# A change to a kernel

A Trainium2 kernel in raw Bass. Each change is traced through the code before it is run; then its result is given, and at the end why.

## The inputs

From the reference program:

~~~python
kernel_name = 'mk_decoder_postln_d1_seqx_r2_d645f7'
~~~

The reference program's inputs, by name, type and shape:

~~~text
x: float32 [32, 100, 512]
ctx_1024: float32 [32, 722, 512]
L0_attn_Wq: float32 [512, 512]
L0_attn_Wk: float32 [512, 512]
L0_attn_Wv: float32 [512, 512]
L0_attn_Wo: float32 [512, 512]
L0_attn_bo: float32 [512]
L0_attn_w: float32 [16]
L0_attn_v: float32 [16]
L0_xattn_Wq: float32 [512, 512]
L0_xattn_bq: float32 [512]
L0_xattn_Wk: float32 [512, 512]
L0_xattn_bk: float32 [512]
L0_xattn_Wv: float32 [512, 512]
L0_xattn_bv: float32 [512]
L0_xattn_Wo: float32 [512, 512]
L0_xattn_bo: float32 [512]
L0_ffn_w_gate: int32 [1536, 512]
L0_ffn_w_up: int32 [1536, 512]
L0_ffn_w_down: int32 [512, 1536]
~~~

## The kernel

This version passes the check below. Parts that the changes do not touch are left out, as marked.

~~~python
from contextlib import ExitStack
import math
import concourse.bass as bass
from concourse import mybir
B, T, S, D, H = 32, 100, 722, 512, 16
HD = D // H
F = 1536
P = 128
KD = D // P
KF = F // P
N = B * T
GT = 640
NG = N // GT
TT = GT // P
HALF = GT // 2
# ... lines 16 to 35 left out
def wait_apart(eng, sem, value, passed):
    wait(eng, sem, value)
    eng.sem_inc(passed, 1)
# ... lines 39 to 50 left out
class Split:
    def __init__(self, sb, name, shape):
        self.parts = [sb(name + "_high", shape, F32R), sb(name + "_low", shape, F32R)]
    def __getitem__(self, part):
        return self.parts[part]
def split_weights(raws, targets, staging, sem_loaded, sem_high, sem_low, present=0):
# ... lines 57 to 59 left out
    def load(sp, which=every):
        for n in which:
            wait(sp, sem_high, KD * (n - 1))
            wait(sp, sem_low, KD * (n - 1))
            sp.dma_start(staging[n % 2], raws[n]).then_inc(sem_loaded[n % 2], 16)
    def high(act, which=every, chunks=range(KD)):
        for n in which:
            for k in chunks:
                wait(act, sem_loaded[n % 2], loaded(n))
                act.activation(targets[n][0][:, k, :], staging[n % 2][:, k, :], ACT.Copy).then_inc(sem_high, 1)
    def low(dve, which=every, chunks=range(KD)):
        for n in which:
            for k in chunks:
                wait(dve, sem_high, KD * n + k + 1)
                wait(dve, sem_loaded[n % 2], loaded(n))
                dve.tensor_tensor(targets[n][1][:, k, :], staging[n % 2][:, k, :],
# ... lines 76 to 82 stand in the diff
    TOTAL = NG * UNITS
    BEFORE = 11
    V_RING = 3
    V_UNIT = (8, 9, 18, 19, 20)
    HH = H // 2
# ... lines 88 to 92 left out
    with ExitStack() as ctx, ExitStack() as of_attention, ExitStack() as of_units, ExitStack() as of_outputs:
        def sb(name, shape, dt=F32):
            return of_attention.enter_context(nc.sbuf_tensor("A_" + name, shape, dt))
        def right(held, name, shape, dt=F32):
            return held.enter_context(nc.sbuf_tensor(name, shape, dt, side="right"))
        def unit_sb(name, shape, dt=F32):
            return right(of_units, "A_" + name, shape, dt)
        def out_sb(name, shape, dt=F32):
            return right(of_outputs, "C_" + name, shape, dt)
        def psum(name):
            return ctx.enter_context(nc.psum_tensor("A_" + name, [P, 512], F32))
        staging = [right(ctx, f"wstage{i}", [P, KD, D]) for i in range(2)]
        ident = cross_w("ident", [P, P], F32)
        minus_half = cross_w("minus_half", [P, 1], F32)
        largest = cross_w("biggest1", [P, 1], F32), cross_w("biggest_all", [P, 1], F32), cross_w("inexact", [P, 1], I32)
        W = [Split(unit_sb, n, [P, KD, D]) for n in ("wq", "wk", "wv")]
# ... lines 109 to 119 left out
        vs = [sb(f"v{i}", [T, D]) for i in range(3)]
# ... lines 121 to 124 left out
        neg_max = sb("neg_max", [T, 2, H])
        rowsum, inv = sb("rowsum", [T, 2, HH]), sb("inv", [T, 2, HH])
# ... lines 127 to 131 left out
        first_loaded = [sem("A_first_loaded0"), sem("A_first_loaded1")]
# ... lines 133 to 137 left out
        next_loaded, consts = sem("A_next_loaded"), sem("A_consts")
# ... lines 139 to 157 left out
        def slot(s, i):
            first, last = units_before(s), units_before(s + 1)
# ... lines 160 to 168 left out
        bo_b, bq_c = out_sb("bo_b", [P, D]), out_sb("bq_c", [P, KD])
        oraw, os = out_sb("oraw", [P, KD, GT]), Split(out_sb, "o", [P, KD, GT])
        xb = out_sb("xb", [P, TT, D])
        r = [out_sb(f"r{i}", [P, D]) for i in range(2)]
        stats = [out_sb(f"stats{i}", [P, 6]) for i in range(2)]
        mv = [out_sb(f"mv{i}", [P, 2]) for i in range(2)]
        var_eps = [out_sb(f"var_eps{i}", [P, 1]) for i in range(2)]
        rstd = [out_sb(f"rstd{i}", [P, 1]) for i in range(2)]
        x1 = out_sb("x1", [P, TT, D])
        x1s = Split(out_sb, "x1s", [P, KD, GT])
        qo = out_sb("qo", [P, KD, GT])
        ints = [out_sb(f"ints{j}", [P, F], I32) for j in range(3)]
        piece_max = out_sb("piece_max", [P, 3])
# ... lines 182 to 187 stand in the diff
        w_loaded_c = [sem("C_w_loaded0"), sem("C_w_loaded1")]
        w_high_c, w_low_c = sem("C_w_high"), sem("C_w_low")
        o_loaded = sem("C_o_loaded")
        o_high, o_low = sem("C_o_high"), sem("C_o_low")
        xb_loaded, xb_done = sem("C_x_loaded"), sem("C_xb_done")
        y_done, r_done, stat_done, mv_done, eps_done = (sem("C_" + n) for n in
                                                        ("y_done", "r_done", "stat_done", "mv_done", "eps_done"))
        rstd_done, x1_done, x1_stored = sem("C_rstd_done"), sem("C_x1_done"), sem("C_x1_stored")
        tx_done, th_done, tl_done = sem("C_t_done"), sem("C_th_done"), sem("C_tl_done")
        q_done, qf_done = sem("C_q_done"), sem("C_qf_done")
        q_stored = sem("C_q_stored")
        int_loaded, int_max = [sem(f"C_int_loaded{j}") for j in range(3)], sem("C_int_max")
        biggest_done = sem("C_biggest_done")
        assert KD <= NG - 1
        with nc.Block() as block:
            c_load, c_high, c_low = split_weights([r.rearrange("(k p) n -> p k n", p=P) for r in raws], norm_w + cross,
                                                  [t[:, :, :] for t in staging], w_loaded_c, w_high_c, w_low_c, present=2)
            @block.sync
            def _(sp):
                x_cols = xT.rearrange("(k p) t -> p k t", p=P)
                tiled = [d.rearrange("(m p) t -> p m t", p=P) for d in (q_d, k_d, o_d)]
                def load_x(g):
# ... lines 210 to 212 left out
                    sp.dma_start(xraw[:, :, :], x_cols[:, :, col(g * GT, GT)]).then_inc(x_loaded, 16)
# ... lines 214 to 302 left out
                for s in range(B + 3):
# ... lines 304 to 317 left out
                    if s == LAST_UNITS + 1:
                        sp.wait_ge(unit_done, TOTAL)
                        for which in range(2):
                            for h in range(2):
                                sp.wait_ge(qk_stored[which][h], 16 * NG)
                        for i in range(V_RING):
                            sp.wait_ge(v_stored[i], 16 * ((TT * NG - i + V_RING - 1) // V_RING))
                        sp.sem_inc(a_freed, 1)
# ... lines 326 to 345 left out
                sp.sem_inc(b_freed, 1)
# ... lines 347 to 349 left out
                for g in range(NG - 1):
                    if g + 2 < NG:
                        load_x1(g + 2)
                    store(g + 1)
                    if g + 3 < NG:
                        load_o(g + 3)
# ... lines 356 to 364 stand in the diff
                pool.memset(ident[:, :], 0.0).then_inc(consts, 1)
                pool.wait_ge(consts, 2)
                pool.affine_select(out=ident[:, :], in_=ident[:, :], compare_op=ALU.not_equal, fill=1.0,
                                   base=0, pattern=[[-1, P]], channel_multiplier=1).then_inc(consts, 1)
                def split_x(g, k):
# ... lines 370 to 374 left out
                    pool.tensor_tensor(xs[g % 2][1][:, k, :], xraw[:, k, :], xs[g % 2][0][:, k, :].bitcast(F32),
                                       ALU.subtract).then_inc(x_low, 1)
# ... lines 377 to 390 left out
                def add_bias(g, i):
                    if i == 0:
                        pool.wait_ge(xb_loaded, 16 * (g + TT))
                    pool.tensor_tensor(xb[:, i, :], xb[:, i, :], bo_b[:, :], ALU.add).then_inc(xb_done, 1)
                pool.memset(minus_half[:, :], -0.5).then_inc(consts, 1)
                second = slice(HALF, GT)
                pool.wait_ge(first_loaded[1], 16)
# ... lines 398 to 400 left out
                pool.tensor_tensor(xs[0][1][:, :, second], xraw[:, :, second], xs[0][0][:, :, second].bitcast(F32),
                                   ALU.subtract).then_inc(x_low, 1)
# ... lines 403 to 414 left out
                for s in range(1, B + 2):
# ... lines 416 to 420 left out
                    for g in range(2, NG):
# ... lines 422 to 425 left out
                for g in range(NG):
                    add_bias(g, 0)
                    add_bias(g, 1)
                    for i in range(TT):
                        n = TT * g + i
                        pool.wait_ge(eps_done, n + 1)
                        wait(pool, x1_done, n - 1)
                        pool.tensor_tensor(rstd[n % 2][:, :], var_eps[n % 2][:, :], minus_half[:, :], ALU.pow)\
# ... lines 434 to 439 stand in the diff
                    if n == 0:
                        act.wait_ge(wq_loaded[k], 16)
                        tile = slice(k * P, (k + 1) * P)
                        act.activation(W[0][0][:, :, tile], staging[0][:, :, tile], ACT.Copy).then_inc(w_high, 1)
                        return
                    raw = (staging[1], wv_raw)[n - 1]
                    act.wait_ge(w_loaded[n], 16)
                    act.activation(W[n][0][:, k, :], raw[:, k, :], ACT.Copy).then_inc(w_high, 1)
# ... lines 448 to 454 left out
                def take_unit(u):
                    g, r = divmod(u, UNITS)
                    act.wait_ge(unit_done, u + 1)
                    if r in V_UNIT:
                        n = TT * g + V_UNIT.index(r)
                        wait(act, v_stored[n % V_RING], 16 * (n // V_RING))
                        act.activation(v_out[n % V_RING][:, :], ps_u[u % 3][:, 0:D], ACT.Copy).then_inc(unit_out, 1)
# ... lines 462 to 465 left out
                    act.activation(qk_out[which][h][:, m, :], ps_u[u % 3][:, 0:HALF], ACT.Copy).then_inc(unit_out, 1)
                def exps(b, half):
                    act.wait_ge(max_done, 2 * b + half + 1)
                    wait(act, inv_done, 2 * (b - 1) + half + 1)
                    for i in range(HH):
                        h = HH * half + i
                        head = e[b % 2][0:T, h, 0:T]
                        act.activation(head, head, ACT.Exp, bias=neg_max[:, b % 2, h:h + 1],
                                       accum_out=rowsum[:, half, i:i + 1]).then_inc(exp_done, 1)
                def take_result(b):
                    act.wait_ge(pv_done, b + 1)
                    wait(act, o_stored[b % 2], 16 * (b // 2))
                    act.activation(oo[b % 2][:, :, :], ps_o[:, :].rearrange("p (m t) -> p m t", m=QUADS)[:, :, 0:T],
                                   ACT.Copy).then_inc(o_done, 1)
# ... lines 480 to 491 left out
                for k in range(KD):
                    act.activation(xs[0][0][:, k, 0:HALF], xraw[:, k, 0:HALF], ACT.Copy).then_inc(first_high, 1)
# ... lines 494 to 503 left out
                for s in range(B + 3):
# ... lines 505 to 521 left out
                    if s == B + 1:
                        c_high(act, [1])
                for i in range(TT):
                    high_o(1, i)
                for g in range(NG):
                    for i in range(TT):
                        high_x1(g, i)
                    if g + 2 < NG:
                        for i in range(TT):
                            high_o(g + 2, i)
                    if g == 0:
# ... lines 533 to 538 stand in the diff
                    for k in range(KD):
                        dve.wait_ge(w_high, KD * n + k + 1)
                        if n == 0:
                            dve.wait_ge(wq_loaded[k], 16)
                            tile = slice(k * P, (k + 1) * P)
                            dve.tensor_tensor(W[0][1][:, :, tile], staging[0][:, :, tile],
                                              W[0][0][:, :, tile].bitcast(F32), ALU.subtract).then_inc(w_low, 1)
                            continue
                        raw = (staging[1], wv_raw)[n - 1]
                        dve.wait_ge(w_loaded[n], 16)
                        dve.tensor_tensor(W[n][1][:, k, :], raw[:, k, :], W[n][0][:, k, :].bitcast(F32),
                                          ALU.subtract).then_inc(w_low, 1)
                def table_arguments(m):
                    if m == 0:
                        dve.wait_ge(rows_loaded, 32)
                        dve.wait_ge(consts, 1)
# ... lines 555 to 709 left out
            def _(pe):
# ... lines 711 to 767 left out
                def project_q(g):
                    pe.wait_ge(tl_done, TT * (g + 1))
                    for u in range(QU):
                        n, m, h = QU * g + u, u // 2, u % 2
                        wait(pe, qf_done, n - 3)
                        products(pe, ps_q[u % 4][:, 0:HALF], SPLIT, KD,
                                 lambda a, k: norm_w[1][a][:, k, m * P:(m + 1) * P],
                                 lambda b, k: x1s[b][:, k, h * HALF:(h + 1) * HALF]).then_inc(q_done, 1)
                def between(s, i):
                    if s == B + 1 and i > 1:
                        if i == 2:
                            pe.wait_ge(w_low_c, KD)
# ... lines 780 to 786 left out
                pe.wait_ge(consts, 3)
# ... lines 788 to 803 left out
                for g in range(NG):
                    for i in range(TT):
                        transpose_x1(g, i)
                        if g + 1 < NG:
                            project_o(g + 1, i)
# ... lines 809 to 815 stand in the diff
    PARTS = 3
    PART = -(-S // PARTS)
    BANK_HALF = 256
    HALVES = ((0, 362), (362, S))
# ... lines 820 to 823 left out
    RUN = ST * 32
# ... lines 825 to 832 left out
    SLOTS = 4
    RESULT_AT = {1: QUADS * B - 2, 5: QUADS * B - 1}
    TURNED_FREE = {5: QUADS * B - 2, 16: QUADS * B - 1}
# ... lines 836 to 842 stand in the diff
        class Region:
            def __init__(self, start, end):
                self.at, self.end = start, end
            def __call__(self, name, shape, dt=F32):
                held = nc.alloc_sbuf_tensor_at(name, shape, dt, offset=self.at)
# ... lines 848 to 859 stand in the diff
        qraw = rest("D_qraw", [P, QUADS, T])
        qs = rest("D_queries", [P, QUADS, BLOCKS, 32])
        vs = [rest("D_values0", [P, ST, D]), None]
        e = [rest(f"D_e{i}", [P, 2, ST * P]) for i in range(2)]
        turned = [rest(f"D_turned{i}", [P, BLOCKS, 4, RUN]) for i in range(2)]
# ... lines 865 to 901 stand in the diff
        of_head = ps_s[:, :].rearrange("p (h a c) -> p h a c", h=4, a=PARTS)
        def psum(name):
            return ctx.enter_context(nc.psum_tensor(name, [P, 512], F32))
        ps_t = [psum(f"E_ps_t{i}") for i in range(2)]
        ps_g, ps_u = [psum(f"E_ps_g{i}") for i in range(2)], [psum(f"E_ps_u{i}") for i in range(2)]
        with ExitStack() as of_attention:
            ps_p = [of_attention.enter_context(nc.psum_tensor(f"D_ps_p{i}", [P, 512], F32)) for i in range(2)]
# ... lines 909 to 915 stand in the diff
        s_done, max_done, exp_done = sem("D_s_done"), sem("D_max_done"), sem("D_exp_done")
        left_bank = sem("D_left_bank")
        inv_done, turn_done = sem("D_inv_done"), sem("D_turn_done")
# ... lines 919 to 924 left out
        def moved_count(quad):
            return 16 * BLOCKS * BLOCKS * (quad // QUADS + 1)
        def moved_sem(quad):
            return moved[quad % QUADS]
# ... lines 929 to 943 left out
        turn, unit_count, before = {}, {}, []
# ... lines 945 to 975 left out
        y_done, t_done, th_done, tl_done = (sem("E_" + n) for n in ("y_done", "t_done", "th_done", "tl_done"))
        gu_done, silu_done, h_done, hh_done, hl_done = (sem("E_" + n) for n in
                                                        ("gu_done", "silu_done", "h_done", "hh_done", "hl_done"))
        d_done = sem("E_d_done")
        sum_done = {n: sem("E_sum_" + n) for n in "ab"}
        stat_done = {n: sem("E_stat_" + n) for n in "ab"}
        mv_done = {n: sem("E_mv_" + n) for n in "ab"}
        eps_done = {n: sem("E_eps_" + n) for n in "ab"}
        rstd_done = {n: sem("E_rstd_" + n) for n in "ab"}
        normed = {n: sem("E_norm_" + n) for n in "ab"}
# ... lines 986 to 989 left out
        def groups(eng, body):
            body(0)
            with eng.Fori(1, NG - 1) as g:
# ... lines 993 to 995 left out
        def piece(n):
            if n < 2 * KD:
                return (w_gate, w_up)[n % 2].rearrange("(k p) n -> p k n", p=P)[:, :, n // 2 * FC:(n // 2 + 1) * FC]
            k = (n - 2 * KD) * (KF // KD)
            return w_down[k * P:(k + KF // KD) * P, :].rearrange("(a p) n -> p a n", p=P)
        def split_before(g):
            return KD + TT * (g - 1) if isinstance(g, int) else g * TT + (KD - TT)
        def x1_rows(g, i):
            return (x1b[i % 2] if later(g) else first_x1[i])[:, :]
# ... lines 1005 to 1013 stand in the diff
                o_rows = o_d.rearrange("(m p) t -> p m t", p=P)
                q_rows = cq_d.rearrange("(m p) t -> p m t", p=P)
                def load_ctx(b, k):
                    wait(sp, c_low, KD * b + k - 1)
                    sp.dma_start(craw[k % 2][:, :], c_rows[b, :, k, :]).then_inc(c_loaded[k % 2], 16)
# ... lines 1019 to 1024 left out
                def move(quad):
                    sp.wait_ge(turn_done, 4 * quad + 4)
                    wait(sp, pv_done, quad - 1)
                    for d in range(1, BLOCKS):
                        for a in (0, 2, 1, 3):
                            j = (a + d) % BLOCKS
                            sp.dma_start(pT[quad % 2][32 * j:32 * (j + 1), a, :, :],
                                         turned[quad % 2][32 * a:32 * (a + 1), j, :, :]).then_inc(moved_sem(quad), 16)
                eo_rows = o_d.rearrange("(k p) t -> p k t", p=P)
                def load_o(g):
                    if later(g):
                        sp.wait_ge(o_low, split_before(g))
                    sp.dma_start(oraw[:, :, :], eo_rows[:, :, col(g * GT, GT)]).then_inc(o_loaded, 16)
# ... lines 1038 to 1051 left out
                def load_first_outputs():
                    sp.wait_ge(u_done, max(unit_count[i] for i in unit_count if i[1] == B - 2))
                    sp.wait_ge(c_low, KD * B)
                    sp.dma_start(wo_raw[:, :, :], wo.rearrange("(k p) n -> p k n", p=P)).then_inc(wo_loaded, 16)
                    for par in range(2):
                        sp.wait_ge(stored[par], 16 * (GT * 2 // T // 2 + 1))
                    sp.dma_start(acts_raw[:, :, :], eo_rows[:, :, 0:GT]).then_inc(o_loaded, 16)
# ... lines 1059 to 1071 stand in the diff
                        move(QUADS * b - 1)
                    if b + 2 < B:
                        load_ctx(b + 2, 0)
                        load_ctx(b + 2, 1)
# ... lines 1076 to 1081 left out
                    if b + 2 < B:
                        load_ctx(b + 2, 2)
# ... lines 1084 to 1087 left out
                sp.dma_start(bo_b[:, :], bo.rearrange("(a n) -> a n", a=1).broadcast_to([P, D])).then_inc(bo_loaded, 16)
                for i in range(TT):
                    sp.dma_start(first_x1[i][:, :], x1_d[col(i * P, P), :]).then_inc(x1_loaded[i % 2], 16)
# ... lines 1091 to 1122 left out
            def _(pool):
# ... lines 1124 to 1133 left out
                def split_piece(b, k):
# ... lines 1135 to 1137 left out
                    pool.tensor_copy(cs[b % 2][0][:, k, :], craw[k % 2][:, :]).then_inc(c_high, 1)
                    pool.wait_ge(c_high, KD * b + k + 1)
                    pool.tensor_tensor(cs[b % 2][1][:, k, :], craw[k % 2][:, :],
                                       cs[b % 2][0][:, k, :].bitcast(F32), ALU.subtract).then_inc(c_low, 1)
                last = QUADS * B - 1
                def add_bias(g, i):
# ... lines 1144 to 1148 left out
                    pool.tensor_tensor(rows, rows, bo_b[:, :], ALU.add).then_inc(x1b_done, 1)
# ... lines 1150 to 1154 left out
                def low_h(g):
                    for u in range(HU):
# ... lines 1157 to 1163 left out
                        cols = slice(h * HALF, (h + 1) * HALF)
                        pool.tensor_tensor(hs[1][:, c, cols], gated[u % 2][:, :], hs[0][:, c, cols].bitcast(F32),
                                           ALU.subtract).then_inc(hl_done, 1)
                def low_of(target, source, sem_high, k, sem_low):
                    pool.wait_ge(sem_high, k + 1)
                    pool.tensor_tensor(target[1][:, k, :], source[:, k, :], target[0][:, k, :].bitcast(F32),
                                       ALU.subtract).then_inc(sem_low, 1)
                def body(g):
                    low_h(g)
                    for i in range(TT):
# ... lines 1174 to 1185 stand in the diff
                for s in range(-PAIRS, MAIN):
                    if s >= 0:
                        normalise_first(s)
# ... lines 1189 to 1192 left out
                    if s >= MAIN - 2:
                        for k in range(2):
                            low_of(acts, acts_raw, o_high, 2 * (s - MAIN + 2) + k, o_low)
# ... lines 1196 to 1214 left out
            def _(act):
                def take_keys(b, u):
# ... lines 1217 to 1219 left out
                    act.activation(ks[:, m, first:end], bank("k", b, u)[:, 0:end - first], ACT.Identity,
                                   bias=bk_c[:, m:m + 1]).then_inc(k_done, 1)
                def take_values(b, i):
# ... lines 1223 to 1226 left out
                    act.activation(vs[b % 2][0:rows, i, :], bank("v", b, i)[0:rows, 0:D], ACT.Copy).then_inc(v_done, 1)
                def exps(n):
                    act.wait_ge(max_done, 2 * (n // 2) + 2)
                    wait(act, turn_done, 2 * (n // 2) - 2)
                    act.activation(e[n // 2 % 2][:, n % 2, 0:PARTS * PART].rearrange("p (a c) -> p a c", a=PARTS),
                                   parts_of(n), ACT.Exp, bias=neg_max[:, n % 4:n % 4 + 1],
                                   accum_out=rowsum[:, n % 4:n % 4 + 1]).then_inc(exp_done, 1)
                def normalise_second(s):
                    act.wait_ge(inv_done, 2 * s + 2)
                    head = e[s % 2][:, 1, 0:S]
                    act.activation(head, head, ACT.Copy, scale=inv[:, 2 * (s % 2) + 1:2 * (s % 2) + 2])\
                       .then_inc(norm_done[1], 1)
                def move_diagonal(s):
                    quad = s // 2 - 1
                    act.wait_ge(turn_done, 4 * quad + 4)
                    wait(act, pv_done, quad - 1)
                    for a in ((0, 2), (1, 3))[s % 2]:
# ... lines 1244 to 1252 stand in the diff
                    if s >= STEPS:
                        move_diagonal(s)
                        return
# ... lines 1256 to 1268 left out
                def high_o(g):
# ... lines 1270 to 1272 left out
                    for i in range(TT):
                        cols = slice(i * P, (i + 1) * P)
                        act.activation(acts[0][:, :, cols], oraw[:, :, cols], ACT.Copy).then_inc(o_high, 1)
# ... lines 1276 to 1345 left out
            def _(dve):
# ... lines 1347 to 1351 left out
                def inverse(n):
                    dve.wait_ge(exp_done, n + 1)
                    wait(dve, norm_done[n % 2], n // 2 - 1)
                    dve.reciprocal(inv[:, n % 4:n % 4 + 1], rowsum[:, n % 4:n % 4 + 1]).then_inc(inv_done, 1)
                def turn_blocks(s, h):
                    quad = s // 2
                    dve.wait_ge(norm_done[h], s + 1)
                    if quad > 1:
                        dve.wait_ge(moved_sem(quad - 2), moved_count(quad - 2))
                    dve.transpose(turned[quad % 2][:, :, 2 * (s % 2) + h, :].rearrange("p j (t r) -> p t j r", r=32),
                                  e[s % 2][:, h, :].rearrange("p (t j r) -> p t j r", j=BLOCKS, r=32))\
                       .then_inc(turn_done, 1)
                def take_result(quad):
                    b, m = quad // QUADS, quad % QUADS
                    dve.wait_ge(pv_done, quad + 1)
                    if m == 0:
                        wait(dve, stored[b % 2], 16 * (b // 2))
                    dve.tensor_scalar(oo[b % 2][:, m, :], bank("o", quad, 0)[:, 0:T], bv_c[:, m:m + 1], None, ALU.add)\
# ... lines 1370 to 1380 stand in the diff
                dve.tensor_scalar(inexact[:, :], biggest_all[:, :], EXACT, None, ALU.is_gt).then_inc(flagged, 1)
                def maxima(s):
                    maximum(2 * s)
# ... lines 1384 to 1396 left out
                def add_and_stats(name, n, add):
# ... lines 1398 to 1400 left out
                    dve.bn_stats(stats[name][:, :], r[name][:, :]).then_inc(stat_done[name], 1)
                    wait_apart(dve, stat_done[name], n + 1, passed)
                    dve.bn_aggr(mv[name][:, :], stats[name][:, :]).then_inc(mv_done[name], 1)
# ... lines 1404 to 1406 left out
                def normalise(name, n, dst):
                    dve.wait_ge(rstd_done[name], n + 1)
                    dve.tensor_scalar(dst, r[name][:, :], mv[name][:, 0:1], rstd[name][:, 0:1],
                                      ALU.subtract, ALU.mult).then_inc(normed[name], 1)
                def second_sum(g, i):
                    n = TT * g + i
                    dve.wait_ge(y_done, n + 1)
# ... lines 1414 to 1493 left out
            def _(pe):
                def keys_unit(b, u):
                    m, (first, end) = u // 2, HALVES[u % 2]
                    if u == 0:
                        pe.wait_ge(c_low, KD * (b + 1))
                    wait_bank(pe, "k", b, u)
                    products(pe, bank("k", b, u)[:, 0:end - first], SPLIT, KD,
                             lambda a, k: W[0][a][:, k, m * P:(m + 1) * P],
                             lambda a, k: cs[b % 2][a][:, k, first:end]).then_inc(u_done, 1)
                def values_unit(b, i):
                    rows = P if i < ST - 1 else LAST
                    wait_bank(pe, "v", b, i)
                    products(pe, bank("v", b, i)[0:rows, 0:D], SPLIT, KD,
                             lambda a, k: cs[b % 2][a][:, k, i * P:i * P + rows],
# ... lines 1508 to 1513 stand in the diff
                    def part(j, a):
                        first, end = a * PART, min(a * PART + PART, S)
                        rows = slice(HD * j, HD * (j + 1))
                        return pe.matmul(of_head[:, j, a, 0:end - first],
                                         qs[rows, m, :, :].rearrange("p a q -> p (a q)"), ks[rows, m, first:end],
# ... lines 1519 to 1525 left out
                    pe.wait_ge(left_bank, 2 * (quad + 1))
# ... lines 1527 to 1529 left out
                def weighted_sum(quad):
                    b, m = quad // QUADS, quad % QUADS
                    pe.wait_ge(moved_sem(quad), moved_count(quad))
                    if m == 0:
                        pe.wait_ge(v_done, ST * (b + 1))
                    wait_bank(pe, "o", quad, 0)
                    out = bank("o", quad, 0)
                    for i in range(ST):
                        for j in range(4):
                            c = m * P + j * HD
                            last = pe.matmul(out[HD * j:HD * (j + 1), 0:T], vs[b % 2][:, i, c:c + HD],
# ... lines 1541 to 1547 stand in the diff
                    if later(g):
                        pe.wait_ge(o_low, split_before(g) + i + 1)
                    elif i == 0:
# ... lines 1551 to 1553 left out
                        pe.wait_ge(v_done, ST * B)
                        pe.wait_ge(o_done, TAIL)
                    wait(pe, sum_done["a"], n)
                    products(pe, ps_y[:, :], SPLIT, KD, lambda a, k: acts[a][:, k, i * P:(i + 1) * P],
                             lambda a, k: wos[a][:, k, :]).then_inc(y_done, 1)
# ... lines 1559 to 1566 left out
                def feed_forward(w, view):
                    both = ((0, 0), (0, 1))
                    def gate_and_up(g):
                        for u in range(HU):
# ... lines 1571 to 1574 left out
                            if u == 0:
                                pe.wait_ge(tl_done, TT * g + (HALF + P - 1) // P)
# ... lines 1577 to 1642 left out
def build_decoder(nc, x, xT, ctxT, a_wq, a_wk, a_wv, a_wo, a_bo, a_w, a_v,
                  x_wq, x_bq, x_wk, x_bk, x_wv, x_bv, x_wo, x_bo, w_gate, w_up, w_down, out):
    with ExitStack() as ctx:
        def sem(name):
            return ctx.enter_context(nc.semaphore(name))
        def dram(name, shape):
            return nc.dram_tensor(name, shape, F32, kind="Internal").ap()
        passed = sem("passed")
        q_d, k_d, v_d = dram("self_q", [D, N]), dram("self_k", [D, N]), dram("self_v", [N, D])
        o_d, x1_d = dram("self_o", [D, N]), dram("x1", [N, D])
        cq_d, co_d = dram("cross_q", [D, N]), dram("cross_o", [D, N])
        biggest = ctx.enter_context(nc.sbuf_tensor("biggest", [P, 3], F32))
        with ExitStack() as outer:
# ... lines 1656 to 1662 stand in the diff
           L0_xattn_Wq, L0_xattn_bq, L0_xattn_Wk, L0_xattn_bk, L0_xattn_Wv, L0_xattn_bv, L0_xattn_Wo, L0_xattn_bo,
           L0_ffn_w_gate, L0_ffn_w_up, L0_ffn_w_down):
    import numpy as np
    import concourse.bacc as bacc
    from concourse.bass_utils import run_bass_kernel_spmd
    def columns(bias):
        return np.asarray(bias).reshape(KD, P).T
    tokens = np.asarray(x).reshape(N, D)
    given = {
        "x": tokens, "xT": tokens.T, "ctxT": np.asarray(ctx_1024).transpose(0, 2, 1),
        "a_wq": L0_attn_Wq, "a_wk": L0_attn_Wk, "a_wv": L0_attn_Wv, "a_wo": L0_attn_Wo, "a_bo": L0_attn_bo,
# ... lines 1674 to 1691 left out
~~~

## The check

Each version is built for the chip and then run in the instruction-level simulator with its race detector on. The run must end, and the outputs must be finite and agree with the reference within bounds. A version can fail by a data race, a semaphore race, a deadlock, NaN or inf, wrong values, a read of memory that it has not written, or a refusal by the build. The simulator fills memory that was never written with NaN and refuses most reads of bytes that still belong to an earlier tile. The race detector takes semaphore waits and drains, with what follows from them, as order. Queue order serves between TensorE's matmuls and transposes, except in the row-tile case below; on another engine it does not order a compute instruction's write after an earlier compute instruction's read, whatever the distance. It also counts as data races, when nothing orders them, two engines on one PSUM bank and 32-partition quadrant, reads included; two matmuls from different row tiles of one tiling mode into one bank and quadrant; and two Pool instructions in which different Q7 cores both read or both write the same 16 partitions, the cores being counted from each operand's start partition. A wait on an engine's compute instruction covers its earlier compute instructions. Most reads of SBUF or PSUM bytes last written under another tensor's name are refused, padding included.

## Change 1, to the kernel above

~~~diff
--- before.py
+++ after.py
@@ -76,7 +76,7 @@
                                   targets[n][0][:, k, :].bitcast(F32), ALU.subtract).then_inc(sem_low, 1)
     return load, high, low
 def phase_self_attention(nc, sem, passed, xT, wq, wk, wv, w, v, q_d, k_d, v_d, o_d, x, bo, bq, x1_d, cq_d, raws, cross_w,
-                         w_gate, w_up, w_down, biggest):
+                         w_gate, w_up, w_down, biggest, ctxT):
     next_w = raws[0:2]
     HALVES = 2 * KD
     UNITS = 2 * HALVES + TT
@@ -182,6 +182,11 @@
         norm_w = [Split(lambda n, shape, dt: right(of_outputs, n, shape, dt), n, [P, KD, D]) for n in ("self_wo", "cross_wq")]
         of_attention.close()
         cross = [Split(cross_w, n, [P, KD, D]) for n in ("cross_wk", "cross_wv")]
+        ctx_at = nc.sbuf_base
+        ctx0 = Split(lambda n, shape, dt: nc.alloc_sbuf_tensor_at(n, shape, dt, offset=ctx_at + (n[-3:] == "low") * 4 * KD * S),
+                     "D_ctx0", [P, KD, S])
+        ctx0_raw = [staging[k // 2][:, :, :].rearrange("p k n -> p (k n)")[:, k % 2 * S:(k % 2 + 1) * S] for k in range(KD)]
+        ctx0_loaded, ctx0_high, ctx0_low = sem("C_ctx0_loaded"), sem("C_ctx0_high"), sem("C_ctx0_low")
         ps_y, ps_tx = ps_a, [ps_s[:, 0, :], ps_s[:, 1, :]]
         ps_q = [ps_s[:, 2, :], ps_s[:, 3, :], ps_t[:, :], ps_o[:, :]]
         b_loaded = sem("C_b_loaded")
@@ -356,9 +361,13 @@
                     store_q(g)
                     if g + 1 < KD:
                         load_ints(g + 1)
+                    if g == 2:
+                        sp.wait_ge(w_low_c, 4 * KD)
+                        for k in range(KD):
+                            sp.dma_start(ctx0_raw[k], ctxT.rearrange("b (k p) t -> b p k t", p=P)[0, :, k, :])\
+                              .then_inc(ctx0_loaded, 16)
+                sp.wait_ge(x1_stored, 16 * NG)
                 store_q(NG - 1)
-                sp.wait_ge(x1_stored, 16 * NG)
-                sp.wait_ge(q_stored, 64 * NG)
             @block.gpsimd
             def _(pool):
                 pool.iota(dist_i[:, :], [[-1, T]], base=0, channel_multiplier=1).then_inc(consts, 1)
@@ -434,6 +443,11 @@
                             .then_inc(rstd_done, 1)
                         if i + 2 < TT:
                             add_bias(g, i + 2)
+                for k in range(KD):
+                    pool.wait_ge(ctx0_high, k + 1)
+                    pool.tensor_tensor(ctx0[1][:, k, :], ctx0_raw[k], ctx0[0][:, k, :].bitcast(F32), ALU.subtract)\
+                        .then_inc(ctx0_low, 1)
+                pool.wait_ge(ctx0_low, KD)
             @block.scalar
             def _(act):
                 def high_w(n, k):
@@ -533,6 +547,10 @@
                         act.wait_ge(b_freed, 1)
                         act.wait_ge(pv_done, B)
                         c_high(act, [2, 3])
+                act.wait_ge(ctx0_loaded, 16 * KD)
+                for k in range(KD):
+                    act.activation(ctx0[0][:, k, :], ctx0_raw[k], ACT.Copy).then_inc(ctx0_high, 1)
+                act.wait_ge(ctx0_high, KD)
             @block.vector
             def _(dve):
                 def low_w(n):
@@ -809,7 +827,7 @@
                     if g == 0:
                         pe.wait_ge(w_low_c, 2 * KD)
                     project_q(g)
-    return cross, ident, minus_half, *largest
+    return cross, ident, minus_half, *largest, ctx0, q_stored
 def phase_cross_and_feed_forward(nc, sem, passed, ctxT, cq_d, held, bk, bv, o_d, x1_d, wo, bo, w_gate, w_up, w_down, biggest, out):
     ST = -(-S // P)
     LAST = S - (ST - 1) * P
@@ -836,7 +854,7 @@
     FC = F // KD
     CONVERT_AT = {0: (2,), 1: (3,), 2: (4,), 9: (5,), 11: (6,), 13: (7,), 15: (8,), 17: (9,), 19: (10,), 21: (11,)}
     with ExitStack() as ctx:
-        W, ident, minus_half, biggest1, biggest_all, inexact = held
+        W, ident, minus_half, biggest1, biggest_all, inexact, ctx0, q_stored = held
         every_weight = 2 * 2 * KD * D * 4
         one_ctx = 2 * KD * S * 4
         low = nc.sbuf_base - every_weight
@@ -848,12 +866,13 @@
                 self.at += -(-4 * math.prod(shape[1:]) // 32) * 32
                 assert self.at <= self.end
                 return held
-        rest_size = 104576
+        rest_size = 104512
         rest_at = (nc.sbuf_usable_end - rest_size) // 32 * 32
         inputs = Region(nc.sbuf_base, rest_at)
-        cs = [None, Split(inputs, "D_ctx1", [P, KD, S])]
-        middle_at = inputs.at
-        cs[0] = Split(inputs, "D_ctx0", [P, KD, S])
+        even_at, odd_at = inputs.at, inputs.at + one_ctx
+        inputs.at = odd_at
+        cs = [ctx0, Split(inputs, "D_ctx1", [P, KD, S])]
+        raw_at = inputs.at
         craw = [inputs(f"D_craw{i}", [P, S]) for i in range(2)]
         rest = Region(rest_at, nc.sbuf_usable_end)
         ks = rest("D_keys", [P, QUADS, S])
@@ -865,37 +884,39 @@
         vs[1] = rest("D_values1", [P, ST, D])
         pT = [rest(f"D_pT{i}", [P, BLOCKS, 4, RUN]) for i in range(2)]
         oo = [rest(f"D_o{i}", [P, QUADS, T]) for i in range(2)]
-        bk_c, bv_c = rest("D_bk_c", [P, KD]), rest("D_bv_c", [P, KD])
-        neg_max, rowsum, inv = (rest("D_" + n, [P, 4]) for n in ("neg_max", "rowsum", "inv"))
-        middle = Region(middle_at, rest_at)
-        acts = Split(middle, "E_acts", [P, KD, GT])
-        acts_raw = Region(middle.at - 4 * KD * GT, middle.at)("E_acts_raw", [P, KD, GT])
+        columns = rest("D_columns", [P, 5, 4])
+        bk_c, bv_c, neg_max, rowsum, inv = (columns[:, n, :] for n in range(5))
+        even = Region(even_at, odd_at)
+        acts = Split(even, "E_acts", [P, KD, GT])
+        acts_raw = Region(even.at - 4 * KD * GT, even.at)("E_acts_raw", [P, KD, GT])
+        bo_b = even("E_bo_b", [P, D])
+        middle = Region(raw_at, rest_at)
         wos = Split(middle, "E_wo", [P, KD, D])
         wo_raw = Region(middle.at - 4 * KD * D, middle.at)("E_wo_raw", [P, KD, D])
-        bo_b = middle("E_bo_b", [P, D])
         x1b = [middle(f"E_x1b{i}", [P, D]) for i in range(2)]
         first_x1 = [*x1b, None, None, middle("E_x1_last", [P, D])]
         r = {"a": middle("E_r_a", [P, D])}
         y = [middle(f"E_y{i}", [P, D]) for i in range(2)]
         first_x1[2:4] = y
-        stats = {n: middle("E_stats_" + n, [P, 6]) for n in "ab"}
-        mv = {n: middle("E_mv_" + n, [P, 2]) for n in "ab"}
-        var_eps = {n: middle("E_var_eps_" + n, [P, 1]) for n in "ab"}
-        rstd = {n: middle("E_rstd_" + n, [P, 1]) for n in "ab"}
+        stats = {n: even("E_stats_" + n, [P, 6]) for n in "ab"}
+        mv = {n: even("E_mv_" + n, [P, 2]) for n in "ab"}
+        var_eps = {n: even("E_var_eps_" + n, [P, 1]) for n in "ab"}
+        rstd = {n: even("E_rstd_" + n, [P, 1]) for n in "ab"}
         EARLY = 5
         PIECES = 3 * KD
-        first = Region(low, middle_at)
+        first, odd = Region(low, even_at), Region(odd_at, raw_at)
         oraw = first("E_oraw", [P, KD, GT])
         x2 = first("E_x2", [P, TT, D])
-        r["b"] = first("E_r_b", [P, D])
-        gated = [first(f"E_gated{i}", [P, HALF]) for i in range(2)]
-        early_at = first.at
+        r["b"] = odd("E_r_b", [P, D])
+        gated = [odd(f"E_gated{i}", [P, HALF]) for i in range(2)]
+        early_at = first.at, odd.at
         hidden = Region(rest_at, nc.sbuf_usable_end)
         hs = Split(hidden, "E_hidden", [P, KF, GT])
         late_at = hidden.at
         def weights(name, dt):
-            early, late = Region(early_at, middle_at), Region(late_at, nc.sbuf_usable_end)
-            return [(early if n < EARLY else late)(f"E_{name}{n}", [P, F], dt) for n in range(PIECES)]
+            places = [Region(early_at[0], even_at)] * 2 + [Region(early_at[1], raw_at)] * (EARLY - 2)
+            places += [Region(late_at, nc.sbuf_usable_end)] * (PIECES - EARLY)
+            return [place(f"E_{name}{n}", [P, F], dt) for n, place in enumerate(places)]
         w_int, w_f32, w_f32r = weights("w_int", I32), weights("w_f32", F32), weights("w_f32r", F32R)
         with ExitStack() as of_attention:
             ps_s = of_attention.enter_context(nc.psum_tensor("D_ps_s", [P, 4 * PARTS * BANK_HALF], F32))
@@ -909,7 +930,6 @@
         ps_d, ps_y = psum("E_ps_d"), psum("E_ps_y")
         b_loaded, consts = sem("D_b_loaded"), sem("D_consts")
         c_loaded = [sem("D_c_loaded0"), sem("D_c_loaded1")]
-        first_loaded = [sem(f"D_first_loaded{k}") for k in range(KD)]
         c_high, c_low = sem("D_c_high"), sem("D_c_low")
         q_loaded, q_done = sem("D_q_loaded"), sem("D_q_done")
         u_done, k_done, v_done = sem("D_u_done"), sem("D_k_done"), sem("D_v_done")
@@ -1005,9 +1025,6 @@
         def place(t, n):
             return t[n][:, :].rearrange("p (k n) -> p k n", n=FC if n < 2 * KD else D)
         with nc.Block() as block:
-            spare = vs[1][:, :, :].rearrange("p a n -> p (a n)")
-            first_raw = [craw[0][:, :], craw[1][:, :], spare[:, 0:S], spare[:, S:2 * S]]
-            assert 2 * S <= (ST - 1) * D
             @block.sync
             def _(sp):
                 c_rows = ctxT.rearrange("b (k p) t -> b p k t", p=P)
@@ -1059,13 +1076,14 @@
                 def load_weights(n):
                     wait(sp, int_done, n - SLOTS + 1)
                     sp.dma_start(place(w_int, n), piece(n)).then_inc(int_loaded[n % SLOTS], 16)
-                for k in range(KD):
-                    sp.dma_start(first_raw[k], c_rows[0, :, k, :]).then_inc(first_loaded[k], 16)
                 sp.dma_start(bk_c[:, :], bk).then_inc(b_loaded, 16)
                 sp.dma_start(bv_c[:, :], bv).then_inc(b_loaded, 16)
+                load_ctx(1, 0)
+                load_ctx(1, 1)
+                sp.wait_ge(q_stored, 64 * NG)
                 load_q(0)
-                for k in range(KD):
-                    load_ctx(1, k)
+                load_ctx(1, 2)
+                load_ctx(1, 3)
                 for b in range(B - 1):
                     load_q(b + 1)
                     if b > 0:
@@ -1174,12 +1192,12 @@
                         add_bias(g + 1, i)
                         rstd_of("b", TT * g + i)
                         rstd_of("a", TT * (g + 1) + i)
+                pool.wait_ge(q_stored, 64 * NG)
                 for i in range(2):
                     pool.memset(e[i][:, :, S:ST * P], 0.0).then_inc(consts, 1)
                     pool.memset(vs[i][:, ST - 1, :], 0.0).then_inc(consts, 1)
                 pool.memset(qs[:, :, :, :], 0.0).then_inc(consts, 1)
                 pool.wait_ge(consts, 6)
-                pool.wait_ge(c_low, KD)
                 pool.wait_ge(all_max, 1)
                 pool.partition_all_reduce(biggest_all[:, :], biggest1[:, :], P, bass.bass_isa.ReduceOp.max)\
                     .then_inc(all_max, 1)
@@ -1244,9 +1262,8 @@
                         rows = slice(32 * a, 32 * (a + 1))
                         act.dma_start(pT[quad % 2][rows, a, :, :], turned[quad % 2][rows, a, :, :])\
                            .then_inc(moved_sem(quad), 16)
-                for k in range(KD):
-                    act.wait_ge(first_loaded[k], 16)
-                    act.activation(cs[0][0][:, k, :], first_raw[k], ACT.Copy).then_inc(c_high, 1)
+                act.sem_inc(c_high, KD)
+                act.wait_ge(q_stored, 64 * NG)
                 act.wait_ge(consts, 6)
                 act.wait_ge(b_loaded, 32)
                 def step(s):
@@ -1370,11 +1387,7 @@
                        .then_inc(o_done, 1)
                 dve.tensor_reduce(biggest1[:, :], biggest[:, :], AX.X, ALU.max).then_inc(all_max, 1)
                 dve.memset(of_head[:, :, PARTS - 1, PART - 1:PART], FAR).then_inc(consts, 1)
-                for k in range(KD):
-                    dve.wait_ge(c_high, k + 1)
-                    dve.wait_ge(first_loaded[k], 16)
-                    dve.tensor_tensor(cs[0][1][:, k, :], first_raw[k], cs[0][0][:, k, :].bitcast(F32),
-                                      ALU.subtract).then_inc(c_low, 1)
+                dve.sem_inc(c_low, KD)
                 dve.wait_ge(b_loaded, 32)
                 dve.wait_ge(consts, 6)
                 dve.wait_ge(all_max, 2)
@@ -1508,6 +1521,8 @@
                              lambda a, k: W[1][a][:, k, :]).then_inc(u_done, 1)
                 def scores(quad):
                     b, m = quad // QUADS, quad % QUADS
+                    if quad == 0:
+                        pe.wait_ge(consts, 6)
                     pe.wait_ge(q_done, quad + 1)
                     pe.wait_ge(k_done, KU * b + 2 * m + 2)
                     wait(pe, exp_done, 4 * quad)
@@ -1541,7 +1556,6 @@
                                              pT[quad % 2][:, :, j, 32 * i:32 * i + QB],
                                              start=(i == 0), stop=(i == ST - 1), tile_position=(0, HD * j))
                     last.then_inc(pv_done, 1)
-                pe.wait_ge(consts, 6)
                 last = QUADS * B - 1
                 def project_o(g, i):
                     n = TT * g + i
@@ -1656,7 +1670,7 @@
             def cross_w(name, shape, dt):
                 return outer.enter_context(nc.sbuf_tensor(name, shape, dt))
             held = phase_self_attention(nc, sem, passed, xT, a_wq, a_wk, a_wv, a_w, a_v, q_d, k_d, v_d, o_d, x, a_bo,
-                                        x_bq, x1_d, cq_d, (a_wo, x_wq, x_wk, x_wv), cross_w, w_gate, w_up, w_down, biggest)
+                                        x_bq, x1_d, cq_d, (a_wo, x_wq, x_wk, x_wv), cross_w, w_gate, w_up, w_down, biggest, ctxT)
             phase_cross_and_feed_forward(nc, sem, passed, ctxT, cq_d, held, x_bk, x_bv, co_d, x1_d, x_wo, x_bo,
                                          w_gate, w_up, w_down, biggest, out)
 def kernel(x, ctx_1024, L0_attn_Wq, L0_attn_Wk, L0_attn_Wv, L0_attn_Wo, L0_attn_bo, L0_attn_w, L0_attn_v,
~~~

### Trace

1. The hunks in order.
   - The signature gains `ctxT`.
   - `ctx0` (two halves of 4\*4\*722 = 11552 B) is placed at `ctx_at = nc.sbuf_base`. `ctx0_raw` views `staging`. There are three new semaphores.
   - The sync queue loads context 0 at `g == 2`. Its wait on `q_stored` goes, and `x1_stored` is waited before the last `store_q`.
   - Pool makes the low half and Activation the high half.
   - The return value and `held` grow.
   - The second phase's regions become `even`, `odd` and `middle`, with `columns` for five small tensors and `rest_size` 104512.
   - `first_loaded` and `first_raw` go.
   - The sync queue issues two `load_ctx` before the `q_stored` wait.
   - Pool gains a `q_stored` wait and loses `c_low, KD`.
   - Activation and Vector use `sem_inc` on `c_high` and `c_low`.
   - The PE wait on `consts` moves into `scores`.

2. Load of context 0. NG = 5, so `g` runs 0..3 and 2 is reached. The wait is `w_low_c, 4 * KD` = 16. `low` waits `sem_high` per chunk, so 16 means Activation and Vector have both finished reading `staging`. Each staging tensor holds 2048 elements and two slices need 1444. The DMA writes and later reads both use the `wstage` name. Could the wait hang? Activation does `c_high(act, [2, 3])` at `g == 0`. Vector's matching call is in left-out lines. By then the sync queue has issued `store(3)`, so only lows tied to the last group could block, and nothing printed ties them there.

3. Conversion. Activation waits `ctx0_loaded, 16 * KD` = 64, the full count of four DMAs, which the Trainium skill requires before data is certain to have landed. Pool waits `ctx0_high, k + 1` and reads SBUF only. Both close with a wait on their own last count, so both halves are complete when the block ends.

4. What lay under `ctx0`? Left-side attention tensors. Activation itself earlier waited `b_freed` and `pv_done, B`, and the A-phase outputs were covered by `a_freed`. The new writes come later still.

5. Room for `ctx0` below the right-side tensors. Printed bytes from the top:
   - staging 16384, biases 2080, oraw 10240, os 20480
   - xb 10240, r 4096, small ones 256, x1 10240
   - x1s 20480, qo 10240, ints 18432, piece_max 32, norm_w 32768

   They sum to 155968. With U the usable end, `base + 23104 + 155968 = base + 179072 <= U` is needed. The second phase needs `base` + 46208 (both contexts) + 28672 (`middle`: wos 16384, x1b 4096, last 2048, r 2048, y 4096) + 104512 = `base + 179392`. The old middle (51456 after 23104) with 104576 needed `base + 179136`, so the new layout takes 256 B more. With about 208 KiB (212992) usable and about 672 B of small tensors plus 32768 of cross weights below base, base is near 33440 and the need is 212832. That leaves 160 B, less whatever the builder holds at the bottom. It is tight, but the 64 B cut in `rest_size` fits a total that was counted.

6. The other regions.
   - `even`: 20480 + 2048 + 256 = 22784 of 23104.
   - `first`: 20480 of 32768, leaving 12288 = two pieces exactly.
   - `odd`: 2048 + 2560 = 4608, plus three pieces of 18432 = 23040 of 23104.
   - `rest`: through `oo` 104416, plus `columns` 96 = 104512, exact.
   - `hidden`: 61440 + 7\*6144 = 104448, fits.

7. Piece 11 now ends at 104448 and covers both `bk_c` and `bv_c` (bytes 104416..104448). Is `bv_c` still read? `take_result` reads it for the last quad. The same piece covers `oo[1]`, whose last store follows every `take_result`; a load legal for `oo[1]` is therefore legal for `bv_c`. The maxima, sums and inverses lie beyond 104448.

8. Lifetimes in the new regions. Batch 30 is even, so `acts` in `even` needs the units of B-2 done: `sp.wait_ge(u_done, max(... i[1] == B - 2))` stands before `acts_raw`. `bo_b` now lies there too, and its load is later on the same queue. `stats` and the others are first written after `y_done`, behind all units on PE. `wos` and `wo_raw` follow `c_low, KD * B`, the last read of `craw`. Items in `odd` need batch 31's units; the old items in W and context 1 needed the same last unit, since it reads both. The load waits for the pieces are left out.

9. Removal of the final `q_stored` wait: the last store may still read `qo` when the second block starts. `qo` sits at U-104736..U-94496, and `rest` starts near U-104512, so it lies under `D_keys`, apart from up to 224 B below that nobody uses early. Early writes are `craw` (ending near U-127360, under norm_w), `columns` (under staging, already read), Vector's `biggest1` (below base), and in PSUM `of_head` and PE's first unit banks. Keys are written by Activation after its `q_stored` wait, and the memsets by Pool after its own. `load_q(0)` reads `cq_d` after `sp.wait_ge(q_stored, 64 * NG)`. Norm_w's last reads precede `qf_done`, which the last `store_q` needs.

10. Order between blocks: PE's first keys read `ctx0` with only `c_low, KD`, which Vector raises, while Pool and Activation wrote the data. This needs a barrier at block end. The closing waits on each writer, and the earlier closing waits on the sync queue alone, are consistent with one; the block's code is not printed.

11. Semaphores. `load_ctx(1, 0)` waits `c_low` 3, which only Vector's +4 can meet, since Pool's first increment needs that very load. Later thresholds 4, 5, 6 then follow, and PE's wait at 4 is met by Vector. `c_high`: Activation's +4 and Pool's first +1 are unordered. Is that a semaphore race? Pool waits 4\*1+0+1 = 5, and only both together reach 5; no printed wait stands at 4 or less. Closed.

12. Deadlock: Vector raises `c_low` after two unblocked instructions. The sync queue then loads, waits `q_stored` (already issued DMAs), and `load_ctx(1, 2)` at 5 waits on Pool's split of piece (1,0). Pool needs `consts` 6 (5 own, 1 Vector) and `all_max` from Vector. No cycle.

13. PE without `consts`: early units write `bank("k", ...)`, while Vector's memset touches `ps_s`. `ps_s` holds six banks and `ps_p` two, so live unit banks fit only `ps_p`; the mapping is left out. `scores(0)` waits 6 before reading `qs`, and precedes `weighted_sum`, which reads padded `vs`.

14. Weighing: no fault was followed to a failure. The riskiest new access is the last `qo` store running into the second block. It is closed by `act.wait_ge(q_stored, 64 * NG)` before the keys are written. Remaining doubt is the tight space and the left-out waits. The forecast is a pass.

Verdict before the run: it passes the check (chance of passing: 80 in 100).

### Result

The version passed the check.

## Why change 1 passed

A near version failed with a data race:

~~~text
RaceCondition: Single-core race (core 0)
READ(cross_wq_low) without proper synchronization with prior op WRITE(D_ctx0_high_49) which is Activation instruction #737, but this READ is only synchronized with Activation instructions through #736.
Prior Instruction I-2661 : ACT Activation wait:S[C_biggest_done]>=12 out=[dt.float32r@D_ctx0_high_49_set:[[2888, 128], [1, 722]]] in=[dt.float32@wstage0_set:[[2048, 128], [1, 722]], 0, 1, 0] func=ActivationFunctionType.Copy  update:S[C_ctx0_high]++1
[cut]
~~~

From that version to this one (the hunks that bear on the fault; 2 others are left out):

~~~diff
--- before.py
+++ after.py
@@ -183,5 +183,5 @@
         of_attention.close()
         cross = [Split(cross_w, n, [P, KD, D]) for n in ("cross_wk", "cross_wv")]
-        ctx_at = nc.sbuf_base + 2 * 4 * KD * S
+        ctx_at = nc.sbuf_base
         ctx0 = Split(lambda n, shape, dt: nc.alloc_sbuf_tensor_at(n, shape, dt, offset=ctx_at + (n[-3:] == "low") * 4 * KD * S),
                      "D_ctx0", [P, KD, S])
@@ -549,6 +549,4 @@
                         c_high(act, [2, 3])
                 act.wait_ge(ctx0_loaded, 16 * KD)
-                act.wait_ge(y_done, TT * NG)
-                act.wait_ge(biggest_done, 3 * KD)
                 for k in range(KD):
                     act.activation(ctx0[0][:, k, :], ctx0_raw[k], ACT.Copy).then_inc(ctx0_high, 1)
@@ -869,11 +867,11 @@
                 assert self.at <= self.end
                 return held
-        rest_size = 104576
+        rest_size = 104512
         rest_at = (nc.sbuf_usable_end - rest_size) // 32 * 32
         inputs = Region(nc.sbuf_base, rest_at)
-        cs = [None, Split(inputs, "D_ctx1", [P, KD, S])]
-        middle_at = inputs.at
-        cs[0] = ctx0
-        inputs.at += one_ctx
+        even_at, odd_at = inputs.at, inputs.at + one_ctx
+        inputs.at = odd_at
+        cs = [ctx0, Split(inputs, "D_ctx1", [P, KD, S])]
+        raw_at = inputs.at
         craw = [inputs(f"D_craw{i}", [P, S]) for i in range(2)]
         rest = Region(rest_at, nc.sbuf_usable_end)
~~~

The place most likely to break is the write of `ctx0` while the first phase still uses its right-side tensors. `norm_w` is the last of these; its bottom is 155968 B below the usable end U. The second phase needs U to be at least `nc.sbuf_base` + 179392, so `norm_w` starts at `nc.sbuf_base` + 23424 or higher. `ctx_at = nc.sbuf_base` puts `ctx0` in bytes 0 to 23104 above that base, clear of it. Only closed attention tensors lay there.

The near version used `nc.sbuf_base + 2 * 4 * KD * S`, bytes 23104 to 46208. Its high half, 23104 to 34656, lies over `cross_wq_low`, the lowest 8192 B of `norm_w`. Its Activation queue waited `y_done` and `biggest_done`, neither of which covers the last `project_q`, which reads `norm_w[1]`. The message gives READ(cross_wq_low) against Activation's write of `D_ctx0_high_49`; the reader is likely a `project_q` matmul, as its instruction is cut. The new version moves the write away and drops both waits, and `even_at, odd_at` puts context 1 above `ctx0`.

The deciding rule, from the message and the check: a write and a read of the same bytes by two engines need proper synchronization between them, by semaphore waits and drains or what follows from them.

On a chip. No chip run of this version is shown, and a pass in the simulator leaves that open.

The trace in hindsight. The forecast was right. Step 5 decided it: its 155968 and 179392 put the bottom of `norm_w` at least 320 B above the end of `ctx0`, though it treats this as room and not as a race. Step 14 named the last `qo` store as the riskiest access; the near version broke at `cross_wq_low` instead. Steps 2, 4, 8, 10 and 13 rested partly on left-out lines: Vector's `c_low` call, the earlier order of the attention tensors, the piece-load waits, the block's end and the bank mapping. The pass settles these for the simulator, the tight space and the unprinted block barrier included.

To carry over. When a buffer for the next phase is placed at a fixed address while the current phase still runs, sum the other side's live tensors in bytes, and for each one it overlaps find the waits or drains, or what follows from them, that put the write after that tensor's last reads and writes.
